# A change to a kernel

A Trainium2 kernel in Tile for eight cores. Each change is traced through the code before it is run; then its result is given, and at the end why.

## The inputs

From the reference program:

~~~python
kernel_name = 'mk_adaln_d1_jaxref_r8_09cd5b'
_drawn_inputs = setup_float32
def setup_float32(seed: int=0):
    np.random.seed(seed)
    _w = jnp.asarray
    def _L0_attn_setup():
        import jax, jax.numpy as jnp
        import numpy as np
        D = 128
        key = jax.random.key(0)
        ks = jax.random.split(key, 7)
        s = 1.0 / np.sqrt(D)
        return {'x': jax.random.normal(ks[0], (4, 256, D), dtype=jnp.float32), 'Wq': jax.random.uniform(ks[1], (D, D), jnp.float32, -s, s), 'bq': jax.random.uniform(ks[2], (D,), jnp.float32, -s, s), 'Wk': jax.random.uniform(ks[3], (D, D), jnp.float32, -s, s), 'bk': jax.random.uniform(ks[4], (D,), jnp.float32, -s, s), 'Wv': jax.random.uniform(ks[5], (D, D), jnp.float32, -s, s), 'bv': jax.random.uniform(ks[6], (D,), jnp.float32, -s, s)}
    _L0_attn_in = _L0_attn_setup()
    def _L0_ffn_setup():
        import jax, jax.numpy as jnp
        import numpy as np
        EMBED_DIM = 128
        HIDDEN_DIM = 512
        NUM_EXPERTS = 8
        TOP_K = 2
        key = jax.random.key(0)
        ks = jax.random.split(key, 4)
        std1 = float(np.sqrt(2.0 / EMBED_DIM))
        std2 = float(np.sqrt(2.0 / HIDDEN_DIM))
        x = jax.random.normal(ks[0], (1, 256, EMBED_DIM), dtype=jnp.float32)
        w_router = jax.random.normal(ks[1], (EMBED_DIM, NUM_EXPERTS), dtype=jnp.float32) * 0.02
        w1 = jax.random.normal(ks[2], (NUM_EXPERTS, EMBED_DIM, HIDDEN_DIM), dtype=jnp.float32) * std1
        b1 = jnp.zeros((NUM_EXPERTS, HIDDEN_DIM), dtype=jnp.float32)
        w2 = jax.random.normal(ks[3], (NUM_EXPERTS, HIDDEN_DIM, EMBED_DIM), dtype=jnp.float32) * std2
        b2 = jnp.zeros((NUM_EXPERTS, EMBED_DIM), dtype=jnp.float32)
        return {'x': x, 'w_router': w_router, 'w1': w1, 'b1': b1, 'w2': w2, 'b2': b2}
    _L0_ffn_in = _L0_ffn_setup()
    _L0_c = _w((lambda *s: np.random.randn(*s).astype(np.float32) * 0.05)(4, 128))
    _L0_wmod = _w((lambda *s: np.random.randn(*s).astype(np.float32) * 0.05)(128, 6 * 128) * 128 ** (-0.5))
    _d = {'L0_attn_x': _L0_attn_in['x'], 'L0_attn_Wq': _L0_attn_in['Wq'], 'L0_attn_bq': _L0_attn_in['bq'], 'L0_attn_Wk': _L0_attn_in['Wk'], 'L0_attn_bk': _L0_attn_in['bk'], 'L0_attn_Wv': _L0_attn_in['Wv'], 'L0_attn_bv': _L0_attn_in['bv'], 'L0_ffn_w_router': _L0_ffn_in['w_router'], 'L0_ffn_w1': _L0_ffn_in['w1'], 'L0_ffn_b1': _L0_ffn_in['b1'], 'L0_ffn_w2': _L0_ffn_in['w2'], 'L0_ffn_b2': _L0_ffn_in['b2'], 'L0_c': _L0_c, 'L0_wmod': _L0_wmod}
    _x0 = _d['L0_attn_x']
    _d['L0_attn_x'] = jax.random.normal(jax.random.fold_in(jax.random.key(0), 1), (4, 1024, 128), dtype=_x0.dtype)
    del _x0
    return _d
def setup_float32(seed=0):
    import zlib
    import numpy as np
    out = dict(_drawn_inputs(seed))
    spreads = {'L0_ffn_b1': (0.0, 0.8), 'L0_ffn_b2': (0.0, 0.8)}
    factors = {'L0_attn_bq': 3.924, 'L0_attn_bk': 8.0, 'L0_attn_bv': 3.66}
    for name, (base, spread) in spreads.items():
        noise = np.random.default_rng([zlib.crc32(name.encode()), seed]).standard_normal(out[name].shape)
        drawn = base * np.exp(spread * noise) if base else spread * noise
        out[name] = jnp.asarray(drawn.astype(out[name].dtype))
    for name, factor in factors.items():
        out[name] = (out[name] * factor).astype(out[name].dtype)
    return out
def setup_inputs():
    return {k: jnp.asarray(v).astype(jnp.bfloat16) for k, v in setup_float32(0).items()}
~~~

## The kernel

This version passes the check below.

~~~python
from contextlib import ExitStack
import concourse.bass as bass
from concourse import mybir
from concourse.libnrt import (
    PhysicalAddress,
    get_dma_mask_from_physical,
    logical_to_physical_core_id,
)
ACT = mybir.ActivationFunctionType
ALU = mybir.AluOpType
AX = mybir.AxisListType
BF16 = mybir.dt.bfloat16
F32 = mybir.dt.float32
U32 = mybir.dt.uint32
P = 128
D = 128
E = 8
H = 512
NC = 8
T = 4
ARMS = 256
PIECES = ((0, 2), (2, 2))
NT = 2 * T
def input_shard_spec():
    batch = ("core_a", "core_b")
    return {
        "L0_attn_x": (batch, None, None),
        "L0_c": (batch, None),
    }
def _send_plan(arm):
    rank = arm.logical % NC
    node = arm.node_id_4
    base = arm.logical - rank
    phys = [logical_to_physical_core_id(base + r, node, trn_type="TRN2") for r in range(NC)]
    masks = [get_dma_mask_from_physical(phys[r], phys[0]) for r in range(NC)]
    return rank, PhysicalAddress.from_phys(phys[0], node_id=node), masks
def kernel(tc, ins, outs):
    nc = tc.nc
    out = outs[0]
    x = ins["L0_attn_x"]
    ET = mybir.EngineType
    with ExitStack() as ctx:
        const = ctx.enter_context(tc.sbuf_pool(name="const", bufs=1))
        work = ctx.enter_context(tc.sbuf_pool(name="work", bufs=2))
        gpool = ctx.enter_context(tc.sbuf_pool(name="gpool", bufs=3))
        psT = ctx.enter_context(tc.psum_pool(name="psT", bufs=2))
        psM = ctx.enter_context(tc.psum_pool(name="psM", bufs=2))
        def big():
            return psS.tile([P, 1024], F32, name="big", tag="big")
        def stt(dtype=F32):
            return psT.tile([P, 512], dtype, name="stt", tag="stt")
        def mid(dtype=F32):
            return psM.tile([P, 512], dtype, name="mid", tag="mid")
        front = ExitStack()
        attn = ExitStack()
        ps1 = front.enter_context(tc.psum_pool(name="ps1", bufs=1))
        ps_t = [ps1.tile([P, 512], BF16, name=f"ps_t{g}", tag=f"t{g}") for g in range(3)]
        ps_x = mid()
        ps_g = ps1.tile([P, 512], F32, name="ps_g")
        every = [const.tile([P, NC, n * D], BF16, name=f"every{t0}") for t0, n in PIECES]
        for ev in every:
            nc.vector.memset(ev[:].bitcast(U32), 0)
        with tc.manual_schedule():
            junk = const.tile([P, 512], BF16, name="junk")
            nc.gpsimd.memset(junk[:], 0.5)
            ident = const.tile([P, P], BF16, name="ident")
            nc.gpsimd.memset(ident[:], 1.0)
            nc.gpsimd.affine_select(
                out=ident[:], in_=ident[:], compare_op=ALU.is_equal, fill=0.0, base=0,
                pattern=[[-1, P]], channel_multiplier=1,
            )
            epst = const.tile([P, 1], F32, name="epst")
            nc.gpsimd.memset(epst[:], 1e-5)
            one4 = const.tile([P, 4], F32, name="one4")
            nc.gpsimd.memset(one4[:, 0:4:2], 0.0)
            nc.gpsimd.memset(one4[:, 1:4:2], 1.0)
            unfold = const.tile([P, P], BF16, name="unfold")
            nc.gpsimd.tensor_copy(out=unfold[:], in_=ident[:])
            nc.gpsimd.memset(unfold[0:1, :], -1.0)
            nc.gpsimd.memset(unfold[:, 0:1], 0.0)
            e0 = const.tile([1, P], BF16, name="e0")
            nc.gpsimd.memset(e0[:], 0.0)
            nc.gpsimd.memset(e0[:, 0:1], 1.0)
            xn = const.tile([P, NT, D], BF16, name="xn")
            nc.gpsimd.memset(xn[:, :, 0:1], 1.0)
            gqk = const.tile([P, D], BF16, name="gqk")
            nc.gpsimd.memset(gqk[:, 0:1], 0.0)
            eidx = const.tile([P, E], F32, name="eidx")
            nc.gpsimd.iota(eidx[:], pattern=[[1, E]], base=0, channel_multiplier=0,
                           allow_small_or_imprecise_dtypes=True)
            mhalf = const.tile([P, 2], F32, name="mhalf")
            nc.gpsimd.memset(mhalf[:], -0.5)
            vt = const.tile([P, NT, D + 1], BF16, name="vt")
            nc.gpsimd.memset(vt[:, :, D : D + 1], 1.0)
        cc = ctx.enter_context(
            tc.collective(replica_groups=[list(range(NC))], shared_outs=[ev[:] for ev in every], sems=2)
        )
        recv = cc.sems
        with tc.manual_schedule():
            nc.scalar.preload_act_table_set("natural_log_exp_and_others")
            xs = const.tile([P, 2, T, D], BF16, name="xs")
            x_v = x.rearrange("b (h p j) d -> (b p) h j d", h=2, p=P, j=T)
            nc.sync.dma_start(out=xs[:, 0], in_=x_v[:, 0])
            nc.scalar.dma_start(out=xs[:, 1], in_=x_v[:, 1])
            ccol = const.tile([P, 1], BF16, name="ccol")
            nc.sync.dma_start(out=ccol[:], in_=ins["L0_c"].rearrange("b d -> d b"))
            wmod = const.tile([P, 6, D], BF16, name="wmod")
            nc.scalar.dma_start(out=wmod[:], in_=ins["L0_wmod"].rearrange("k (s d) -> k s d", s=6))
            wq = const.tile([P, D], BF16, name="wq")
            nc.sync.dma_start(out=wq[:], in_=ins["L0_attn_Wq"][:, :])
            wk = const.tile([P, D], BF16, name="wk")
            nc.scalar.dma_start(out=wk[:], in_=ins["L0_attn_Wk"][:, :])
            wv = const.tile([P, D], BF16, name="wv")
            nc.sync.dma_start(out=wv[:], in_=ins["L0_attn_Wv"][:, :])
            bq = const.tile([P, 1], BF16, name="bq")
            nc.sync.dma_start(out=bq[:], in_=ins["L0_attn_bq"].rearrange("(d o) -> d o", o=1))
            bv = const.tile([1, D], BF16, name="bv")
            nc.sync.dma_start(out=bv[:], in_=ins["L0_attn_bv"].rearrange("(o d) -> o d", o=1))
            rank_sp = nc.sync.partition_id()
            half = rank_sp % 2
            half_pe = nc.tensor.partition_id() % 2
            xo = const.tile([P, T, D], BF16, name="xo")
            nc.sync.dma_start(
                out=xo[:],
                in_=x[:, bass.ds(half * (T * P), T * P), :].rearrange("b (p j) d -> (b p) j d", p=P),
            )
            w1 = const.tile([P, E, P, 4], BF16, name="w1")
            w2 = const.tile([P, E, 4, D], BF16, name="w2")
            wr = const.tile([P, E], BF16, name="wr")
            b1 = const.tile([P, E, 4], BF16, name="b1")
            b2 = const.tile([E, D], BF16, name="b2")
            for g in range(0, E, 2):
                nc.sync.dma_start(
                    out=w2[:, g : g + 2],
                    in_=ins["L0_ffn_w2"][g : g + 2].rearrange("e (p c) d -> p e c d", p=P),
                )
                if g == 0:
                    nc.sync.dma_start(out=b2[:], in_=ins["L0_ffn_b2"][:, :])
                    nc.sync.dma_start(out=wr[:], in_=ins["L0_ffn_w_router"][:, :])
                    nc.sync.dma_start(out=b1[:], in_=ins["L0_ffn_b1"].rearrange("e (p c) -> p e c", p=P))
                nc.sync.dma_start(
                    out=w1[:, g : g + 2],
                    in_=ins["L0_ffn_w1"][g : g + 2].rearrange("e d (p c) -> d e p c", p=P),
                )
            ce = const.tile([P, 1], F32, name="ce")
            nc.scalar.activation(out=ce[:], in_=ccol[:], func=ACT.Exp, scale=-1.0)
            xt = xs[:].rearrange("p h j d -> p (h j) d")
            st = const.tile([P, NT, 6], F32, name="st")
            mean = const.tile([P, NT], F32, name="mean")
            var = const.tile([P, NT], F32, name="var")
            dif = const.tile([P, NT], F32, name="dif")
            rstd = const.tile([P, NT], F32, name="rstd")
            lnv = const.tile([P, NT], F32, name="lnv")
            sc = const.tile([P, P], BF16, name="sc")
            def bn(t):
                nc.vector.bn_stats(out=st[:, t], in_=xt[:, t])
            def agg0(g):
                s = slice(g * 4, g * 4 + 4)
                nc.vector.tensor_tensor(out=dif[:, s], in0=st[:, s, 1], in1=st[:, s, 4], op=ALU.subtract)
                nc.vector.tensor_tensor(out=mean[:, s], in0=st[:, s, 1], in1=st[:, s, 4], op=ALU.add)
                nc.vector.tensor_tensor(out=var[:, s], in0=st[:, s, 2], in1=st[:, s, 5], op=ALU.add)
            def agg1(g):
                s = slice(g * 4, g * 4 + 4)
                nc.vector.scalar_tensor_tensor(
                    out=dif[:, s], in0=dif[:, s], scalar=32.0, in1=dif[:, s], op0=ALU.mult, op1=ALU.mult
                )
                nc.vector.tensor_scalar(
                    out=mean[:, s], in0=mean[:, s], scalar1=0.5, scalar2=None, op0=ALU.mult
                )
            def agg2(g):
                s = slice(g * 4, g * 4 + 4)
                nc.vector.tensor_tensor(out=var[:, s], in0=var[:, s], in1=dif[:, s], op=ALU.add)
                nc.scalar.activation(out=lnv[:, s], in_=var[:, s], func=ACT.Ln, scale=1.0 / D, bias=epst[:])
                nc.scalar.activation(out=rstd[:, s], in_=lnv[:, s], func=ACT.Exp, scale=-0.5)
            def warm(k, n=512, dst=None):
                dst = ps_x if dst is None else dst
                for _ in range(k):
                    nc.tensor.matmul(dst[:, 0:n], lhsT=junk[:, 0:P], rhs=junk[:, 0:n], start=True, stop=True)
            warm(6)
            ps_w = mid()
            nc.tensor.matmul(ps_w[:, 0:128], lhsT=wq[:], rhs=wk[:], start=True, stop=True)
            nc.tensor.matmul(ps_w[:, 128:129], lhsT=wk[:], rhs=bq[:], start=True, stop=True)
            mqk = const.tile([P, D], BF16, name="mqk")
            uq = const.tile([P, 1], F32, name="uq")
            ps_v = stt()
            nc.tensor.matmul(ps_v[:, 0:128], lhsT=wv[:], rhs=ident[:], start=True, stop=True)
            wvT = const.tile([P, D], BF16, name="wvT")
            warm(2)
            for t in range(5):
                bn(t)
            agg0(0)
            bn(5)
            agg1(0)
            bn(6)
            agg2(0)
            nc.scalar.copy(out=mqk[:], in_=ps_w[:, 0:128])
            nc.scalar.copy(out=uq[:], in_=ps_w[:, 128:129])
            nc.scalar.copy(out=wvT[:], in_=ps_v[:, 0:128])
            bn(7)
            nc.vector.tensor_scalar(out=ce[:], in0=ce[:], scalar1=1.0, scalar2=None, op0=ALU.add)
            agg0(1)
            nc.vector.reciprocal(out=ce[:], in_=ce[:])
            agg1(1)
            nc.vector.tensor_scalar(
                out=sc[:], in0=ccol[:].to_broadcast([P, P]), scalar1=ce[:], scalar2=None, op0=ALU.mult
            )
            agg2(1)
            ps_m = stt()
            for i, s in enumerate((0, 1, 3, 4)):
                nc.tensor.matmul(ps_m[:, i : i + 1], lhsT=wmod[:, s], rhs=sc[:, 0:1], start=True, stop=True)
            for i, s in enumerate((2, 5)):
                nc.tensor.matmul(ps_g[:, i * D : i * D + D], lhsT=sc[:], rhs=wmod[:, s], start=True, stop=True)
            modc = const.tile([P, 4], F32, name="modc")
            gsg = const.tile([P, 2, D], F32, name="gsg")
            gab = const.tile([P, 2, D], F32, name="gab")
            gate = const.tile([P, 2, D], F32, name="gate")
            def gate_op(i, step):
                raw = ps_g[:, i * D : i * D + D]
                if step == 0:
                    nc.vector.tensor_scalar(
                        out=gsg[:, i], in0=raw, scalar1=0.0, scalar2=-0.5, op0=ALU.is_ge, op1=ALU.add
                    )
                elif step == 1:
                    nc.vector.scalar_tensor_tensor(
                        out=gab[:, i], in0=raw, scalar=4.0, in1=gsg[:, i], op0=ALU.mult, op1=ALU.mult
                    )
                else:
                    nc.vector.scalar_tensor_tensor(
                        out=gate[:, i], in0=gab[:, i], scalar=0.5, in1=gsg[:, i], op0=ALU.max, op1=ALU.mult
                    )
            uT = const.tile([P, NT, P], BF16, name="uT")
            groups = ((0, 4), (4, 2), (6, 2))
            nmr3 = const.tile([P, 1], F32, name="nmr3")
            def xn_tile(t):
                if t == 3:
                    nc.scalar.activation(
                        out=xn[:, t, 1:D], in_=xt[:, t, 1:D], func=ACT.Identity, scale=rstd[:, t : t + 1],
                        bias=nmr3[:],
                    )
                else:
                    eng = nc.gpsimd if t == 7 else nc.vector
                    eng.tensor_scalar(
                        out=xn[:, t, 1:D], in0=xt[:, t, 1:D], scalar1=mean[:, t : t + 1],
                        scalar2=rstd[:, t : t + 1], op0=ALU.subtract, op1=ALU.mult,
                    )
                g = 0 if t < 4 else (t - 4) // 2 + 1
                i = t - groups[g][0]
                nc.tensor.transpose(ps_t[g][:, i * P : (i + 1) * P], xn[:, t], ident[:])
            def untranspose(g):
                t0, n = groups[g]
                dst = uT[:, t0 : t0 + n]
                src = ps_t[g][:, 0 : n * P].rearrange("p (j t) -> p j t", j=n)
                if g < 2:
                    nc.scalar.copy(out=dst, in_=src)
                else:
                    nc.vector.tensor_copy(out=dst, in_=src)
            lmod = const.tile([P, P], BF16, name="lmod")
            nqk = const.tile([P, D], BF16, name="nqk")
            nc.vector.scalar_tensor_tensor(
                out=nmr3[:], in0=mean[:, 3:4], scalar=-1.0, in1=rstd[:, 3:4], op0=ALU.mult, op1=ALU.mult
            )
            for t in range(8):
                xn_tile(t)
                if t == 1:
                    nc.vector.tensor_tensor(out=modc[:], in0=ps_m[:, 0:4], in1=one4[:], op=ALU.add)
                if t == 2:
                    nc.vector.tensor_scalar(
                        out=lmod[:, 1:P], in0=unfold[:, 1:P], scalar1=modc[:, 1:2], scalar2=None, op0=ALU.mult
                    )
                    nc.vector.tensor_copy(out=lmod[:, 0:1], in_=modc[:, 0:1])
                if t == 3:
                    nc.tensor.matmul(ps_m[:, 128:256], lhsT=mqk[:], rhs=lmod[:], start=True, stop=True)
                    nc.tensor.matmul(ps_v[:, 128:256], lhsT=lmod[:], rhs=wvT[:], start=True, stop=False)
                    nc.tensor.matmul(ps_v[:, 128:256], lhsT=e0[:], rhs=bv[:], start=False, stop=True)
                    nc.scalar.activation(
                        out=nqk[:, 0:1], in_=ps_m[:, 128:129], func=ACT.Identity, bias=uq[:]
                    )
                    nc.scalar.copy(out=nqk[:, 1:D], in_=ps_m[:, 129:256])
                    untranspose(0)
                if t == 5:
                    nc.tensor.matmul(ps_m[:, 257:384], lhsT=nqk[:], rhs=lmod[:, 1:P], start=True, stop=True)
                    nc.scalar.copy(out=gqk[:, 1:D], in_=ps_m[:, 257:384])
                    untranspose(1)
                warm(1, 128)
            gate_op(0, 0)
            untranspose(2)
            warm(2)
            uTf = uT[:].rearrange("p t q -> p (t q)")
            ps_q0, ps_q1 = mid(), mid()
            nc.tensor.matmul(ps_q0[:, 0:P], lhsT=gqk[:], rhs=uTf[:, bass.ds(half_pe * (T * P), P)],
                             start=True, stop=True)
            nc.tensor.matmul(ps_q1[:, 0 : 3 * P], lhsT=gqk[:], rhs=uTf[:, bass.ds(half_pe * (T * P) + P, 3 * P)],
                             start=True, stop=True)
            qT = const.tile([P, T * P], BF16, name="qT")
            nc.vector.tensor_copy(out=qT[:, 0:P], in_=ps_q0[:, 0:P])
            gate_op(0, 1)
            gate_op(0, 2)
            nc.scalar.copy(out=qT[:, P:512], in_=ps_q1[:, 0 : 3 * P])
            x1 = const.tile([P, T, D], F32, name="x1")
            h2T = const.tile([P, T, P], BF16, name="h2T")
            pss, pTs, pso = {}, {}, {}
            s2 = const.tile([P, T, 6], F32, name="s2")
            mv = const.tile([P, T, 2], F32, name="mv")
            ve = const.tile([P, T], F32, name="ve")
            r2 = const.tile([P, T], F32, name="r2")
            rs = const.tile([P, T], F32, name="rs")
            nmx = const.tile([P, T], BF16, name="nmx")
            def scores(t):
                ps_s = pss[t] = big()
                for g in range(2):
                    nc.tensor.matmul(
                        ps_s[:, g * 512 : (g + 1) * 512], lhsT=qT[:, t * P : (t + 1) * P],
                        rhs=uTf[:, g * 512 : (g + 1) * 512], start=True, stop=True,
                    )
                nc.vector.tensor_reduce(
                    out=nmx[:, t : t + 1], in_=ps_s[:], axis=AX.X, op=ALU.max, negate=True
                )
            def max_row(t):
                row = mid() if t < 2 else pss[t]
                nc.tensor.matmul(row[0:1, 0:P], lhsT=nmx[:, t : t + 1], rhs=ident[:], start=True, stop=True)
                nc.scalar.copy(out=qT[0:1, t * P : (t + 1) * P], in_=row[0:1, 0:P])
            pst = {}
            def scores_t(t):
                for g in range(2):
                    ps_st = pst[t, g] = stt()
                    for k in range(4):
                        nc.tensor.matmul(ps_st[:, k * P : (k + 1) * P], lhsT=uT[:, g * 4 + k],
                                         rhs=qT[:, t * P : (t + 1) * P], start=True, stop=True)
            def exps(t, g):
                if g == 0:
                    pTs[t] = work.tile([P, NT, P], BF16, name="pT", tag="pT")
                nc.scalar.activation(
                    out=pTs[t][:, g * 4 : g * 4 + 4].rearrange("p t q -> p (t q)"), in_=pst[t, g][:], func=ACT.Exp
                )
            def attend(t):
                ps_o = mid()
                for kt in range(NT):
                    nc.tensor.matmul(
                        ps_o[:, 0 : D + 1], lhsT=pTs[t][:, kt], rhs=vt[:, kt], start=(kt == 0), stop=(kt == NT - 1)
                    )
                pso[t] = ps_o
            def ln2(t, steps):
                c = slice(t, t + 1)
                for step in steps:
                    if step == "r":
                        nc.vector.reciprocal(out=rs[:, c], in_=pso[t][:, D : D + 1])
                    elif step == "x":
                        nc.vector.scalar_tensor_tensor(
                            out=x1[:, t], in0=pso[t][:, 0:D], scalar=rs[:, c], in1=xo[:, t],
                            op0=ALU.mult, op1=ALU.add,
                        )
                    elif step == "s":
                        nc.vector.bn_stats(out=s2[:, t], in_=x1[:, t])
                    elif step == "a":
                        nc.vector.bn_aggr(out=mv[:, t], in_=s2[:, t])
                    elif step == "v":
                        nc.vector.tensor_scalar(
                            out=ve[:, c], in0=mv[:, t, 1:2], scalar1=1e-5, scalar2=None, op0=ALU.add
                        )
                        nc.gpsimd.tensor_tensor(out=r2[:, c], in0=ve[:, c], in1=mhalf[:, 0:1], op=ALU.pow)
                    else:
                        xn2 = work.tile([P, D], BF16, name="xn2", tag="xn2")
                        nc.vector.tensor_scalar(
                            out=xn2[:], in0=x1[:, t], scalar1=mv[:, t, 0:1], scalar2=r2[:, c],
                            op0=ALU.subtract, op1=ALU.mult,
                        )
                        if t % 2 == 0:
                            ps_h[t // 2] = stt(BF16)
                        nc.tensor.transpose(
                            ps_h[t // 2][:, (t % 2) * P : (t % 2 + 1) * P], xn2[:], ident[:]
                        )
            ps_h = {}
            def ln2_out(g):
                nc.vector.tensor_scalar(
                    out=h2T[:, 2 * g : 2 * g + 2],
                    in0=ps_h[g][:, 0 : 2 * P].rearrange("p (t q) -> p t q", t=2),
                    scalar1=modc[:, 3:4], scalar2=modc[:, 2:3], op0=ALU.mult, op1=ALU.add,
                )
            front.close()
            psS = attn.enter_context(tc.psum_pool(name="psS", bufs=2, reuse_waits="tile"))
            gbb = const.tile([P, D], BF16, name="gbb")
            b2g = const.tile([E, D], BF16, name="b2g")
            w2g = const.tile([P, E, 4, D], BF16, name="w2g")
            def gate_w2(e):
                for c in range(4):
                    nc.gpsimd.tensor_tensor(out=w2g[:, e, c], in0=w2[:, e, c], in1=gbb[:], op=ALU.mult)
            wvg = const.tile([P, D], BF16, name="wvg")
            nc.vector.tensor_tensor(out=wvg[:], in0=ps_v[:, 128:256], in1=gate[:, 0], op=ALU.mult)
            gate_op(1, 0)
            gate_op(1, 1)
            scores(0)
            ps_vv = [stt() for _ in range(2)]
            for t in range(NT):
                nc.tensor.matmul(ps_vv[t // 4][:, (t % 4) * P : (t % 4 + 1) * P], lhsT=uT[:, t], rhs=wvg[:],
                                 start=True, stop=True)
            for g in range(2):
                nc.scalar.copy(
                    out=vt[:, g * 4 : g * 4 + 4, 0:D], in_=ps_vv[g][:].rearrange("p (t d) -> p t d", t=4)
                )
            scores(1)
            gate_op(1, 2)
            nc.gpsimd.tensor_copy(out=gbb[:], in_=gate[:, 1])
            nc.gpsimd.tensor_tensor(out=b2g[:], in0=b2[:], in1=gbb[0:E, :], op=ALU.mult)
            for e in range(2):
                gate_w2(e)
            max_row(0)
            scores(2)
            scores_t(0)
            exps(0, 0)
            max_row(1)
            scores(3)
            exps(0, 1)
            scores_t(1)
            exps(1, 0)
            max_row(2)
            exps(1, 1)
            attend(0)
            scores_t(2)
            exps(2, 0)
            max_row(3)
            exps(2, 1)
            attend(1)
            scores_t(3)
            exps(3, 0)
            exps(3, 1)
            nc.scalar.preload_act_table_set("gelu_apprx_tanh_and_others")
            attend(2)
            attend(3)
            for step in "r0 x0 s0 r1 a0 x1 v0 s1 a1 v1 r2 n0 x2 s2 n1 a2 g0 v2 r3 x3 s3 a3 v3".split():
                if step == "g0":
                    ln2_out(0)
                else:
                    ln2(int(step[1]), step[0])
            for e in range(2, 8):
                gate_w2(e)
            mine = [const.tile([P, n, D], BF16, name=f"mine{t0}") for t0, n in PIECES]
            acc = const.tile([P, T, D], F32, name="acc")
            wt = const.tile([P, T, E], F32, name="wt")
            h2f = h2T[:].rearrange("p t q -> p (t q)")
            gts = {}
            def up_part(u, part):
                e, t0, n = u
                if u not in gts:
                    gts[u] = gpool.tile([P, 4, T * P], BF16, name="gt", tag="gt")
                w = n * P
                for i in range(2):
                    c = part * 2 + i
                    ps = psF.tile([P, 512], F32, name="up", tag="up")
                    nc.tensor.matmul(ps[:, 0:w], lhsT=w1[:, e, :, c],
                                     rhs=h2f[:, t0 * P : t0 * P + w], start=True, stop=True)
                    nc.scalar.activation(
                        out=gts[u][:, c, 0:w], in_=ps[:, 0:w], func=ACT.Gelu_apprx_tanh,
                        bias=b1[:, e, c : c + 1],
                    )
            ps2 = {}
            def down(u, ts):
                e, t0, n = u
                if u not in ps2:
                    ps2[u] = mid() if u == units[2] else stt()
                for t in ts:
                    for c in range(4):
                        nc.tensor.matmul(
                            ps2[u][:, t * P : (t + 1) * P], lhsT=gts[u][:, c, t * P : (t + 1) * P],
                            rhs=w2g[:, e, c], start=(c == 0), stop=(c == 3),
                        )
            def combine(u):
                e, t0, n = u
                for t in range(n):
                    tt = t0 + t
                    piece = 0 if tt < PIECES[1][0] else 1
                    nc.vector.scalar_tensor_tensor(
                        out=acc[:, tt] if e < E - 1 else mine[piece][:, tt - PIECES[piece][0]],
                        in0=ps2[u][:, t * P : (t + 1) * P], scalar=wt[:, tt, e : e + 1], in1=x1[:, tt] if e == 0 else acc[:, tt],
                        op0=ALU.mult, op1=ALU.add,
                    )
            units = [(0, 0, 2), (1, 0, 2), (0, 2, 2), (1, 2, 2)] + [(e, 0, 4) for e in range(2, 6)]
            units += [(e, t0, n) for t0, n in PIECES for e in (6, 7)]
            attn.close()
            psF = ctx.enter_context(tc.psum_pool(name="psF", bufs=4, reuse_waits="tile"))
            up_part(units[0], 0)
            up_part(units[0], 1)
            warm(3, dst=stt())
            ln2(2, "n")
            up_part(units[1], 0)
            ln2(3, "n")
            ln2_out(1)
            ps_l = mid()
            for t in range(T):
                nc.tensor.matmul(ps_l[:, t * E : (t + 1) * E], lhsT=h2T[:, t], rhs=wr[:], start=True, stop=True)
            up_part(units[1], 1)
            down(units[0], (0, 1))
            lg = const.tile([P, T, E], F32, name="lg")
            nc.vector.tensor_copy(out=lg[:], in_=ps_l[:, 0 : T * E].rearrange("p (t e) -> p t e", t=T))
            top = const.tile([P, T, E], F32, name="top")
            tix = const.tile([P, T, E], U32, name="tix")
            for t in range(T):
                nc.vector.max(out=top[:, t], in_=lg[:, t])
            ld = const.tile([P, T, E], F32, name="ld")
            nc.vector.tensor_tensor(
                out=ld[:], in0=lg[:], in1=top[:, :, 0:1].to_broadcast([P, T, E]), op=ALU.subtract
            )
            for t in range(T):
                nc.vector.max_index(out=tix[:, t], in_max=top[:, t], in_values=lg[:, t])
            th = const.tile([P, T, E], F32, name="th")
            nc.scalar.activation(out=th[:], in_=ld[:], func=ACT.Tanh, scale=0.5)
            tif = const.tile([P, T, 2], F32, name="tif")
            nc.vector.tensor_copy(out=tif[:], in_=tix[:, :, 0:2])
            den = const.tile([P, T, E], F32, name="den")
            nc.vector.tensor_scalar(out=den[:], in0=th[:], scalar1=-1.0, scalar2=1.0, op0=ALU.mult, op1=ALU.add)
            mk = const.tile([P, 2, T, E], F32, name="mk")
            eb = eidx[:].rearrange("p (o e) -> p o e", o=1).to_broadcast([P, T, E])
            for k in range(2):
                nc.vector.tensor_tensor(
                    out=mk[:, k], in0=eb, in1=tif[:, :, k : k + 1].to_broadcast([P, T, E]), op=ALU.is_equal
                )
            nc.vector.reciprocal(out=den[:], in_=den[:])
            nc.vector.tensor_tensor(out=mk[:, 0], in0=mk[:, 0], in1=mk[:, 1], op=ALU.add)
            pe = const.tile([P, T, E], F32, name="pe")
            nc.vector.scalar_tensor_tensor(out=pe[:], in0=th[:], scalar=1.0, in1=den[:], op0=ALU.add, op1=ALU.mult)
            sm = const.tile([P, T], F32, name="sm")
            nc.vector.tensor_reduce(out=sm[:], in_=pe[:], axis=AX.X, op=ALU.add)
            nc.vector.tensor_tensor(out=pe[:], in0=pe[:], in1=mk[:, 0], op=ALU.mult)
            nc.vector.reciprocal(out=sm[:], in_=sm[:])
            nc.vector.tensor_tensor(
                out=wt[:], in0=pe[:], in1=sm[:].rearrange("p (t o) -> p t o", o=1).to_broadcast([P, T, E]),
                op=ALU.mult,
            )
            wtb = const.tile([P, T, E], BF16, name="wtb")
            nc.vector.tensor_copy(out=wtb[:], in_=wt[:])
            ps_wt, ps_b = None, None
            for i in range(1, len(units)):
                u = units[i]
                ts = tuple(range(u[2]))
                nxt = units[i + 1] if i + 1 < len(units) else None
                if nxt:
                    up_part(nxt, 0)
                down(u, ts[: len(ts) // 2])
                if nxt:
                    up_part(nxt, 1)
                down(u, ts[len(ts) // 2 :])
                if i == 3:
                    for v in units[:4]:
                        combine(v)
                elif i == 4:
                    ps_wt = mid(BF16)
                    for t in range(T):
                        nc.tensor.transpose(ps_wt[0:E, t * P : (t + 1) * P], wtb[:, t], ident[:])
                    wT = const.tile([E, T, P], BF16, name="wT")
                    nc.vector.tensor_copy(out=wT[:], in_=ps_wt[0:E, :].rearrange("p (t q) -> p t q", t=T))
                    combine(u)
                elif i == 5:
                    ps_b = mid()
                    for t in range(T):
                        nc.tensor.matmul(ps_b[:, t * P : (t + 1) * P], lhsT=wT[:, t], rhs=b2g[:],
                                         start=True, stop=True)
                    combine(u)
                    nc.vector.tensor_tensor(
                        out=acc[:], in0=ps_b[:].rearrange("p (t d) -> p t d", t=T), in1=acc[:], op=ALU.add
                    )
                elif i > 5:
                    combine(u)
        out_v = out.rearrange("b (h p j) d -> p (b h) (j d)", h=2, p=P)
        for i, (t0, n) in enumerate(PIECES):
            mine_f = mine[i][:].rearrange("p t d -> p (t d)")
            for arm in tc.SwitchCoreId([mybir.EngineType.Pool], n=ARMS):
                rank, pa, masks = _send_plan(arm)
                if rank == 0:
                    if i == 0:
                        cc.wait_entry_barrier(synchronizes=[ev[:] for ev in every])
                    total = sum(bin(m).count("1") for m in masks[1:])
                    cc.wait_inc(recv[i], total, acquire=[every[i][:]])
                else:
                    cc.remote_dma(
                        every[i][:, rank], mine_f, remote_sem=recv[i],
                        pid=pa.pnc, routing_id=pa.rid, dma_engine_mask=masks[rank],
                    )
            with tc.If(rank_sp == 0):
                nc.sync.dma_start(out=out_v[:, 0, t0 * D : (t0 + n) * D], in_=mine_f)
                nc.sync.dma_start(out=out_v[:, 1:NC, t0 * D : (t0 + n) * D], in_=every[i][:, 1:NC])
~~~

## The check

Each version is built for the chip and then run in the instruction-level simulator with its race detector on. The run must end, and the outputs must be finite and agree with the reference within bounds. A version can fail by a data race, a semaphore race, a deadlock, NaN or inf, wrong values, a read of memory that it has not written, or a refusal by the build. The simulator fills memory that was never written with NaN and refuses most reads of bytes that still belong to an earlier tile. Tile gives a tile its slot at its first write; tiles of one tag take their slots in the order in which the code first writes them, while other ready work may be reordered; a deadlock over slots is found when the kernel is built.

## Change 1, to the kernel above

~~~diff
--- before.py
+++ after.py
@@ -261,29 +261,33 @@
             )
             for t in range(8):
                 xn_tile(t)
+                if t == 0:
+                    nc.vector.tensor_tensor(out=modc[:], in0=ps_m[:, 0:4], in1=one4[:], op=ALU.add)
                 if t == 1:
-                    nc.vector.tensor_tensor(out=modc[:], in0=ps_m[:, 0:4], in1=one4[:], op=ALU.add)
-                if t == 2:
                     nc.vector.tensor_scalar(
                         out=lmod[:, 1:P], in0=unfold[:, 1:P], scalar1=modc[:, 1:2], scalar2=None, op0=ALU.mult
                     )
                     nc.vector.tensor_copy(out=lmod[:, 0:1], in_=modc[:, 0:1])
-                if t == 3:
+                if t == 2:
                     nc.tensor.matmul(ps_m[:, 128:256], lhsT=mqk[:], rhs=lmod[:], start=True, stop=True)
-                    nc.tensor.matmul(ps_v[:, 128:256], lhsT=lmod[:], rhs=wvT[:], start=True, stop=False)
-                    nc.tensor.matmul(ps_v[:, 128:256], lhsT=e0[:], rhs=bv[:], start=False, stop=True)
                     nc.scalar.activation(
                         out=nqk[:, 0:1], in_=ps_m[:, 128:129], func=ACT.Identity, bias=uq[:]
                     )
                     nc.scalar.copy(out=nqk[:, 1:D], in_=ps_m[:, 129:256])
+                if t == 3:
                     untranspose(0)
-                if t == 5:
+                if t == 7:
                     nc.tensor.matmul(ps_m[:, 257:384], lhsT=nqk[:], rhs=lmod[:, 1:P], start=True, stop=True)
                     nc.scalar.copy(out=gqk[:, 1:D], in_=ps_m[:, 257:384])
                     untranspose(1)
-                warm(1, 128)
+                    nc.tensor.matmul(ps_v[:, 128:256], lhsT=lmod[:], rhs=wvT[:], start=True, stop=False)
+                    nc.tensor.matmul(ps_v[:, 128:256], lhsT=e0[:], rhs=bv[:], start=False, stop=True)
+                else:
+                    warm(1, 128)
             gate_op(0, 0)
+            gate_op(0, 1)
             untranspose(2)
+            gate_op(0, 2)
             warm(2)
             uTf = uT[:].rearrange("p t q -> p (t q)")
             ps_q0, ps_q1 = mid(), mid()
@@ -293,8 +297,6 @@
                              start=True, stop=True)
             qT = const.tile([P, T * P], BF16, name="qT")
             nc.vector.tensor_copy(out=qT[:, 0:P], in_=ps_q0[:, 0:P])
-            gate_op(0, 1)
-            gate_op(0, 2)
             nc.scalar.copy(out=qT[:, P:512], in_=ps_q1[:, 0 : 3 * P])
             x1 = const.tile([P, T, D], F32, name="x1")
             h2T = const.tile([P, T, P], BF16, name="h2T")
@@ -320,8 +322,8 @@
                 nc.tensor.matmul(row[0:1, 0:P], lhsT=nmx[:, t : t + 1], rhs=ident[:], start=True, stop=True)
                 nc.scalar.copy(out=qT[0:1, t * P : (t + 1) * P], in_=row[0:1, 0:P])
             pst = {}
-            def scores_t(t):
-                for g in range(2):
+            def scores_t(t, gs=(0, 1)):
+                for g in gs:
                     ps_st = pst[t, g] = stt()
                     for k in range(4):
                         nc.tensor.matmul(ps_st[:, k * P : (k + 1) * P], lhsT=uT[:, g * 4 + k],
@@ -354,10 +356,9 @@
                     elif step == "a":
                         nc.vector.bn_aggr(out=mv[:, t], in_=s2[:, t])
                     elif step == "v":
-                        nc.vector.tensor_scalar(
-                            out=ve[:, c], in0=mv[:, t, 1:2], scalar1=1e-5, scalar2=None, op0=ALU.add
+                        nc.gpsimd.scalar_tensor_tensor(
+                            out=r2[:, c], in0=mv[:, t, 1:2], scalar=1e-5, in1=mhalf[:, 0:1], op0=ALU.add, op1=ALU.pow
                         )
-                        nc.gpsimd.tensor_tensor(out=r2[:, c], in0=ve[:, c], in1=mhalf[:, 0:1], op=ALU.pow)
                     else:
                         xn2 = work.tile([P, D], BF16, name="xn2", tag="xn2")
                         nc.vector.tensor_scalar(
@@ -415,9 +416,10 @@
             max_row(2)
             exps(1, 1)
             attend(0)
-            scores_t(2)
+            scores_t(2, (0,))
+            max_row(3)
+            scores_t(2, (1,))
             exps(2, 0)
-            max_row(3)
             exps(2, 1)
             attend(1)
             scores_t(3)
@@ -426,7 +428,7 @@
             nc.scalar.preload_act_table_set("gelu_apprx_tanh_and_others")
             attend(2)
             attend(3)
-            for step in "r0 x0 s0 r1 a0 x1 v0 s1 a1 v1 r2 n0 x2 s2 n1 a2 g0 v2 r3 x3 s3 a3 v3".split():
+            for step in "r0 x0 s0 a0 v0 r1 x1 s1 a1 v1 n0 r2 x2 n1 s2 g0 a2 v2 r3 x3 s3 a3 v3".split():
                 if step == "g0":
                     ln2_out(0)
                 else:
@@ -480,14 +482,14 @@
             up_part(units[0], 0)
             up_part(units[0], 1)
             warm(3, dst=stt())
+            up_part(units[1], 0)
+            up_part(units[1], 1)
             ln2(2, "n")
-            up_part(units[1], 0)
             ln2(3, "n")
             ln2_out(1)
             ps_l = mid()
             for t in range(T):
                 nc.tensor.matmul(ps_l[:, t * E : (t + 1) * E], lhsT=h2T[:, t], rhs=wr[:], start=True, stop=True)
-            up_part(units[1], 1)
             down(units[0], (0, 1))
             lg = const.tile([P, T, E], F32, name="lg")
             nc.vector.tensor_copy(out=lg[:], in_=ps_l[:, 0 : T * E].rearrange("p (t e) -> p t e", t=T))
~~~

### Trace

1. The hunks, in order.
 - Loop over t: the `modc` add moves from t=1 to t=0 and the `lmod` writes from t=2 to t=1. The `ps_m[:, 128:256]` matmul and the `nqk` writes move from t=3 to t=2. The `gqk` matmul and copy and `untranspose(1)` move from t=5 to t=7. The two `ps_v[:, 128:256]` matmuls move from t=3 to t=7, and `warm(1, 128)` is skipped at t=7.
 - `gate_op(0, 1)` and `gate_op(0, 2)` move to either side of `untranspose(2)`, ahead of the `qT` copy.
 - `scores_t` takes `gs`.
 - Step "v": two instructions and `ve` become one `nc.gpsimd.scalar_tensor_tensor` into `r2`.
 - `max_row(3)` moves between the two halves of `scores_t(2)`.
 - The ln2 step string is reordered.
 - Both parts of `up_part(units[1])` move before `ln2(2, "n")`.

2. The t loop, data first. Does each reader still follow its writer?
 - t=0: `modc` reads `ps_m[:, 0:4]`, written by the four `wmod` matmuls issued before the loop; `one4` comes from gpsimd at the start.
 - t=1: `lmod[:, 1:P]` reads `modc[:, 1:2]` and `unfold`; `lmod[:, 0:1]` reads `modc[:, 0:1]`. All 128 columns are written.
 - t=2: the matmul reads `mqk` (copied earlier on ACT) and `lmod`; `nqk[:, 0:1]` and `nqk[:, 1:D]` cover 128 columns.
 - t=7: the next matmul reads the full `nqk` and `lmod[:, 1:P]` and fills `ps_m` columns 257 to 383, which the copy into `gqk[:, 1:D]` reads. `gqk[:, 0:1]` was zeroed by gpsimd.
 - `ps_q0` reads `gqk` after the loop. Every byte has its writer first.

3. Could the engines now wait in a ring inside this loop?
 - DVE order: nmr3, xn0, modc, xn1, lmod twice, xn2, xn4, xn5, xn6, gate, gate, untranspose(2), gate.
 - PE order: the ps_m and ps_g matmuls, T0, warm, T1, warm, T2, mm128, warm, T3, warm, T4 to T6 with warms, T7, mm257, and the two ps_v matmuls.
 - ACT order: the two nqk writes, xn3, untranspose(0), the gqk copy, untranspose(1).
 - `modc` needs only PE work issued before T0, and T0 needs xn0, which precedes `modc` on DVE. mm128 needs `lmod` from t=1, before xn2, on which T2 waits. The nqk writes on ACT precede xn3, and they need mm128, which PE issues before T3.
 - At t=7, T7 needs xn7 from gpsimd, which needs only `mean` and `rstd`. The order is acyclic.

4. Does moving `untranspose(1)` to t=7 lose its source? `groups[1]` is (4, 2); T4 and T5 fill `ps_t[1][:, 0:256]` by t=5, while T6 and T7 go to `ps_t[2]`. Each is its own tag in `ps1` and its own bank, and nothing overwrites `ps_t[1]`. The destination `uT[:, 4:6]` is read only after the loop.

5. PSUM accumulation and banks for `ps_v` and `ps_m`. The `lmod` matmul has start=True, and the `e0`/`bv` matmul continues it with stop=True. On the Trainium skill's PSUM page a first matmul clears the written bits of the whole 2 KiB bank, not its data. No other matmul in that bank falls between the pair, so the sum is complete. In `ps_m` every matmul both starts and stops, so columns 0 to 3 keep their data for `modc`. Two engines in the `ps_m` bank (DVE reading `modc`, PE writing 128:256) are a same-tile pair, which Tile serializes by bank; mm128 also depends on `modc` through `lmod`.

6. Slots of "stt" (2): `ps_v`, `ps_m`, then two `ps_vv`. `ps_vv[0]` needs the `gqk` copy; `ps_vv[1]` needs the `wvg` read of `ps_v`, which is issued after the t=7 matmuls and before it. Both are earlier. Slots of "mid": `ps_x` is last written by `warm(2)`, ahead of `ps_q0`, so dropping one warm changes no owner.

7. `gate_op(0, 0..2)`: `gsg`, `gab` and `gate` for i=0 chain on DVE in the same order. They read `ps_g`, filled before the loop and not yet released. `wvg` reads `gate[:, 0]` later. Closed.

8. `max_row(3)` moved. It writes `pss[3][0:1, 0:P]` and `qT[0:1, 384:512]`. `scores_t(2, (1,))` reads `qT[:, 256:384]`, which is disjoint. `scores(3)`, the earlier reader of columns 384:512, and its reduce out of `pss[3]` are issued before, so tracked ordering covers the overwrite. `scores_t(3)` reads the row afterwards.
 - Slots: `pst[2, 0]` waits for `exps(1, 0)` and `pst[2, 1]` for `exps(1, 1)`, both earlier. The ACT row copy sits before `exps(2, 0)` and needs a PE matmul behind `scores_t(2, (0,))` only. `pTs[2]` needs `attend(0)`, also earlier. No ring.
 - `scores_t` elsewhere uses the default (0, 1), so both halves exist for every t.

9. Step "v". The formula is (mv[:, t, 1:2] + 1e-5) pow (-0.5), identical to the two-instruction form. Shapes are [P, 1] throughout, all F32 in SBUF, so the GpSimd ban on PSUM is not touched. The cross-engine edge from `bn_aggr` to gpsimd, and from `r2` back to "n", is an ordinary tile dependency. `ve` is now neither written nor read. Is the opcode legal on this engine with pow as op1? The old line ran pow on gpsimd in `tensor_tensor`; the Trainium skill does not say that the fused form is excluded there. This stays a residual doubt, with no printed line refusing it.

10. The reordered string: r0 x0 s0 a0 v0, then r1 x1 s1 a1 v1, n0, r2 x2, n1, s2, g0, a2 v2, r3 x3 s3 a3 v3. For each t the order r, x, s, a, v holds, and n0 and n1 follow v0 and v1. `ps_h[0]` is created at n0, n1 fills columns 128:256, and g0 reads both. All 23 steps are present, with n2 and n3 left for later as before. `attend(3)` precedes r3.

11. `up_part(units[1])` early: units[1] is (1, 0, 2), reading `h2f[:, 0:256]`, written by g0. `ln2_out(1)` writes the other half. "up" has 4 slots: unit 0 takes four, and unit 1's four each wait for one gelu on ACT, which needs only PE output and `b1`. "gt" has 3 slots for units 0, 1 and 2; unit 3 waits for `down(units[0])`, still earlier. "stt" still goes `ps_h[0]`, warm, `ps_h[1]`, `ps2`: `ps_h[1]` needs g0's read, which precedes it.

12. Weighing: the data moves all have their writers first, the slot order is preserved, and no ring was found. The riskiest new access is the fused gpsimd instruction in step "v", whose operands are SBUF F32 and whose input is closed by `bn_aggr` into `mv`; the only remaining doubt is a build refusal. The forecast is that the version passes.

Verdict before the run: it passes the check (chance of passing: 88 in 100).

### Result

The version was refused by the build.

~~~text
ValueError: I-476: Engine Pool is invalid for TensorScalarPtr instruction. Must be DVE. A scalar_tensor_tensor runs only on the Vector engine (DVE), and the compiler refuses the program. Use nc.vector.scalar_tensor_tensor
~~~

## Trying a fix

The message says that a scalar_tensor_tensor, lowered as TensorScalarPtr, is invalid on Engine Pool and must be on DVE. Change 1 set this off in step "v" of `ln2`, where `nc.gpsimd.scalar_tensor_tensor` adds 1e-5 to `mv[:, t, 1:2]` and raises it to `mhalf`. Trace step 9 left this legality as a doubt, and the doubt was the fault. The other printed scalar_tensor_tensor calls are all on `nc.vector`. A repair can compute `r2` with forms that Pool takes, and keep the add off the vector engine, as the change intended. The kernel already runs a `tensor_scalar` on gpsimd for `xn` at t=7 and the pow as a gpsimd `tensor_tensor`. Splitting the line into those two, through the still-declared `ve`, does that. Sending the fused form to DVE would put the pow on an engine where no printed line runs it.

~~~diff
--- before.py
+++ after.py
@@ -357,7 +357,8 @@
                         nc.vector.bn_aggr(out=mv[:, t], in_=s2[:, t])
                     elif step == "v":
-                        nc.gpsimd.scalar_tensor_tensor(
-                            out=r2[:, c], in0=mv[:, t, 1:2], scalar=1e-5, in1=mhalf[:, 0:1], op0=ALU.add, op1=ALU.pow
+                        nc.gpsimd.tensor_scalar(
+                            out=ve[:, c], in0=mv[:, t, 1:2], scalar1=1e-5, scalar2=None, op0=ALU.add
                         )
+                        nc.gpsimd.tensor_tensor(out=r2[:, c], in0=ve[:, c], in1=mhalf[:, 0:1], op=ALU.pow)
                     else:
                         xn2 = work.tile([P, D], BF16, name="xn2", tag="xn2")
~~~

No scalar_tensor_tensor is left on Pool. The pow line is the one that passed before, and only the add changes engine. `ve` gains a Pool write and a Pool read of the same column, which Tile tracks, and all operands are F32 in SBUF. The new risk is a refusal of the immediate add on gpsimd, since the printed gpsimd `tensor_scalar` takes per-partition scalars. The build stopped early, so a slot or order fault elsewhere may still be hidden, though the trace found none. Chance of passing: 88 in 100.

The patched version passed the check.

The pass confirms that Pool takes the immediate add as `tensor_scalar` and that nothing else in the change fails the check, though no hunk was tested alone and the patched version was not run on a chip. The patch cures the fault for the check. It gives up the single fused instruction: step "v" is again two, both on Pool. Putting only the add on `nc.vector` is another place to mend.

## Why change 1 failed

The rule comes from the message and concerns opcode and engine: a `scalar_tensor_tensor` runs only on the Vector engine. Shapes, dtypes, ordering and slots play no part. Before the change, step "v" was protected because it held no such instruction: a `tensor_scalar` on `nc.vector` did the add and a `tensor_tensor` on gpsimd the pow.

On a chip. The build refuses this version, so no program exists and nothing reaches a chip.

The trace in hindsight. Step 9 went wrong. It asked "Is the opcode legal on this engine with pow as op1?" and closed on "no printed line refusing it". It kept a residual doubt, but leaned on the old line, in which Pool accepts `tensor_tensor` with pow. Those are different instructions.

The printed code gave a hint: every `scalar_tensor_tensor` in the passing kernel is on `nc.vector`, while gpsimd's compute calls are only memset, affine_select, iota, `tensor_copy`, `tensor_tensor` and, for t == 7, `tensor_scalar`. The fused form on gpsimd was therefore new. That hint raises the risk; it does not prove the rule.

Step 12 did name this instruction as the riskiest and a build refusal as the remaining doubt, yet still forecast a pass.

Step 3's DVE order omits xn3 rightly, since t=3 runs on ACT. Step 10's count of 23 steps recounts correctly. Step 7 slips on a detail: it says that the three gate steps read `ps_g`, but `gate_op(0, 2)` reads only `gab` and `gsg`; its ordering conclusion holds all the same. The patched version keeps the moves that steps 3, 6 and 8 traced, and it passes.

To carry over. When a change moves a fused instruction to another engine, check that the engine accepts that exact instruction; its accepting the same ALU op in `tensor_tensor` says nothing, and `scalar_tensor_tensor` is for the Vector engine only.
